# A change to a kernel

A Trainium2 kernel in raw Bass. Each change is traced through the code before it is run; then its result is given, and at the end why.

## The inputs

From the reference program:

~~~python
kernel_name = 'mk_conv_seq_d2_conv_nhwc256_r4_a34858'
~~~

The reference program's inputs, by name, type and shape:

~~~text
x: float32 [16, 16, 16, 64]
L0_conv_w_theta: float32 [64, 8]
L0_conv_w_phi: float32 [64, 8]
L0_conv_w_g: float32 [64, 32]
L0_conv_w_o: float32 [32, 64]
L0_conv_b_o: float32 [64]
L0_conv_sigma: float32 []
L1_conv_W_in: float32 [256, 64]
L1_conv_conv_w: float32 [128, 1, 4]
L1_conv_conv_b: float32 [128]
L1_conv_W_x: float32 [48, 128]
L1_conv_W_dt: float32 [128, 16]
L1_conv_b_dt: float32 [128]
L1_conv_A_log: float32 [128, 16]
L1_conv_Dp: float32 [128]
L1_conv_W_out: float32 [64, 128]
L1_conv_rms_w1: float32 [64]
L1_conv_rms_wf: float32 [64]
L1_conv_ln_w: float32 [64]
L1_conv_ln_b: float32 [64]
~~~

## The kernel

This version passes the check below. Parts that the changes do not touch are left out, as marked.

~~~python
import concourse.bass as bass
from concourse import mybir
from contextlib import ExitStack
F32 = mybir.dt.float32
BF16 = mybir.dt.bfloat16
ALU = mybir.AluOpType
ACT = mybir.ActivationFunctionType
AX = mybir.AxisListType
IMAGES, SIDE, C = 16, 16, 64
L = SIDE * SIDE
POOLED = L // 4
KEY, VAL = C // 8, C // 2
I = 2 * C
N = 16
R = 16
TAPS = 4
DIRS = 4
T = DIRS * L
HALF = T // 2
CHUNKS = L // 128
PADDED = L + 4
EPS = 1e-5
COPIES = 3
SPLIT_ROWS = 32 * COPIES
C_ROW = SPLIT_ROWS
A_RING, H_RING, C_RING = 4, 8, 4
LAG = 3
EXP_LN, SILU = "natural_log_exp_and_others", "silu_and_others"
THETA, PHI, G = 0, 32, 64
class Image:
    def __init__(self, pair, offset):
        self.pair, self.offset = pair, offset
        self.num = 2 * pair + offset
        self.buf = offset % 2
    def __add__(self, d):
        return Image(self.pair, self.offset + d)
def at_least(eng, sem, value):
    if not isinstance(value, int) or value > 0:
        eng.wait_ge(sem, value)
def all_at_least(eng, *waits):
    values = [v if isinstance(v, int) else eng.snap(eng.to_reg(v)) for _, v in waits]
    for (sem, _), value in zip(waits, values):
        at_least(eng, sem, value)
def build(nc, a, out):
    ctx = ExitStack()
    with ctx:
        def sb(name, shape, dt=F32):
            return ctx.enter_context(nc.sbuf_tensor(name, shape, dt))
        def ps(name, shape):
            return ctx.enter_context(nc.psum_tensor(name, shape, F32))
        def sem(name):
            return ctx.enter_context(nc.semaphore(name))
        ident = sb("ident", [128, 128])
# ... lines 54 to 61 left out
        w_conv = sb("w_conv", [128, 2, I])
# ... lines 63 to 66 left out
        diag_d = sb("diag_d", [I, I])
# ... lines 68 to 70 left out
        w_bc = sb("w_bc", [I, C_ROW + N])
# ... lines 72 to 97 left out
        x2 = [sb(f"x2_{q}", [128, L]) for q in range(2)]
# ... lines 99 to 102 left out
        xpad = sb("xpad", [128, DIRS, PADDED])
        u = [sb(f"u_{q}", [I, T]) for q in range(2)]
        gate = [sb(f"gate_{q}", [I, L]) for q in range(2)]
        x2l = [sb(f"x2l_{q}", [128, CHUNKS * C]) for q in range(2)]
# ... lines 107 to 139 left out
        ps_y = ps("ps_y", [128, T])
        ps_w = ps("ps_w", [128, T])
        w0, w1 = ps_w[:, 0:HALF], ps_w[:, HALF:T]
        c_dram = [nc.dram_tensor(f"c_dram_{q}", [N, T], F32, kind="Internal").ap() for q in range(2)]
# ... lines 144 to 151 left out
        qkv_done = sem("qkv_done")
# ... lines 153 to 168 left out
        padded = sem("padded")
        conv_done = sem("conv_done")
# ... lines 171 to 183 left out
        bc_mm = sem("bc_mm")
        hi_done = sem("hi_done")
        c_rows_done = sem("c_rows_done")
# ... lines 187 to 189 left out
        lo_done = sem("lo_done")
        c_stored = sem("c_stored")
        x2l_ps = sem("x2l_ps")
        x2l_done = sem("x2l_done")
# ... lines 194 to 202 left out
        hid_done = sem("hid_done")
# ... lines 204 to 226 left out
        def grid(view):
            return view.rearrange("p (h w) -> p h w", h=SIDE)
# ... lines 229 to 260 left out
        N_LOADS = len(loads) + len(gapped_loads)
        block = ctx.enter_context(nc.Block())
        def program(eng, setup, attend, project, steps, finish):
            setup()
            first = Image(0, 0)
            for part in attend(first):
                part()
            for part in project(first):
                part()
            for part in attend(first + 1):
                part()
            steps(first, None, first + 1, first + 2)
            steps(first + 1, first, first + 2, first + 3)
            with eng.Fori(0, (IMAGES - 4) // 2) as pair:
                for offset in (2, 3):
                    b = Image(pair, offset)
                    steps(b, b + -1, b + 1, b + 2)
            last = Image(0, IMAGES - 1)
            steps(last + -1, last + -2, last, None)
            steps(last, last + -1, None, None)
            for part in finish(last):
                part()
        @block.sync
        def _(sp):
            def setup():
                for dst, src in loads:
                    sp.dma_start(dst, src).then_inc(weights_in, 16)
                sp.wait_ge(gaps_zeroed, 2)
                for dst, src in gapped_loads:
                    sp.dma_start(dst, src).then_inc(weights_in, 16)
            def load_x(j):
                all_at_least(sp, (xb_done, j.num), (qkv_done, j.num))
                sp.wait_ge(weights_ready, 1)
                for half in range(2):
                    sp.dma_start(xt[C * half:C * half + C, :], a["x_t"][j.num, :, :]).then_inc(x_loaded, 16)
            def store_c(j):
                all_at_least(sp, (c_rows_done, j.num + 1), (products, N * (j.num - 1)))
                sp.dma_start(c_dram[j.buf], c_rows[C_ROW:C_ROW + N, :]).then_inc(c_stored, 16)
            def load_c(b, n):
                stored_c = [(c_stored, 16 * (b.num + 1))] if n == 0 else []
                all_at_least(sp, *stored_c, (products, N * b.num + n - C_RING + 1))
                sp.dma_start(c_all[n % C_RING][:, :], c_dram[b.buf][n, :].partition_broadcast(128)
                             ).then_inc(c_loaded[n % C_RING], 16)
            def store_out(j):
                sp.wait_ge(ofin_done, j.num + 1)
                sp.wait_ge(weights_ready, 1)
                sp.dma_start(out[j.num, :, :].rearrange("(k p) c -> p k c", p=128), ofin[:, :, :]
                             ).then_inc(stored, 16)
            def attend(j):
                return [lambda: load_x(j)]
            def project(j):
                return [lambda: store_c(j)]
            def finish(j):
                return [lambda: store_out(j)]
            def steps(b, done, coming, later):
                for n in range(N):
                    load_c(b, n)
                    if n == 8 and later:
                        load_x(later)
                    if n == 14 and coming:
                        store_c(coming)
                    if n == 15 and done:
                        store_out(done)
            program(sp, setup, attend, project, steps, finish)
            sp.wait_ge(stored, 16 * IMAGES)
        @block.tensor
        def _(pe):
            mm = nc.tensor.matmul
            def setup():
                pe.wait_ge(weights_in, 16 * N_LOADS)
                mm(w0[:, 0:I], w_x_dt[:, :], w_dt[:, :], start=True, stop=True).then_inc(step_w_done, 1)
                pe.wait_ge(weights_ready, 1)
            def qkv(j):
                pe.wait_ge(x_loaded, 32 * (j.num + 1))
                at_least(pe, lo_done, j.num)
                mm(w0[:, 0:L], w_qkv[:, :], xt[:, :], start=True, stop=True).then_inc(qkv_done, 1)
            def scores(j):
                pe.wait_ge(pooled_done, j.num + 1)
                for k in range(CHUNKS):
                    mm(w0[:, POOLED * k:POOLED * (k + 1)], theta[:, 128 * k:128 * (k + 1)], phi_p[:, :],
                       start=True, stop=True)
                mm(w0[0:POOLED, 2 * C:4 * C], g_p[:, :], w_o2[:, :], start=True, stop=True
                   ).then_inc(scores_done, 1)
            def attn_turn(j):
                pe.wait_ge(attn_done, j.num + 1)
                pe.wait_ge(gw_done, j.num + 1)
                for k in range(CHUNKS):
                    last = mm(w0[0:POOLED, 128 * k:128 * (k + 1)], attn[:, k, :], ident[:, :], start=True, stop=True)
                last.then_inc(attn_t_ps, 1)
            def attn_out(j):
                pe.wait_ge(attn_t_done, j.num + 1)
                pe.wait_ge(gw_done, j.num + 1)
                mm(w0[:, L:2 * L], gw[:, :], attn_t[:, :], start=True, stop=True).then_inc(o_done, 1)
            def x2_turn(j):
                pe.wait_ge(x2_done, j.num + 1)
                for k in range(CHUNKS):
                    last = mm(w0[:, L + C * k:L + C * (k + 1)], x2[j.buf][0:C, 128 * k:128 * (k + 1)], ident[0:C, 0:C],
                              start=True, stop=True)
                last.then_inc(x2l_ps, 1)
            def mean_square(j):
                pe.wait_ge(x2sq_done, j.num + 1)
                mm(w0[:, 0:L], mean_w[:, :], x2sq[:, :], start=True, stop=True).then_inc(ms_done, 1)
            def conv(j, half):
                pe.wait_ge(padded, 2 * DIRS * j.num + DIRS * (half + 1))
                if half == 0:
                    pe.wait_ge(x2l_done, j.num + 1)
                else:
                    at_least(pe, hid_done, j.num - 1)
                for tap2 in range(2):
                    mm(ps_w[:, HALF * half:HALF * (half + 1)], w_conv[:, tap2, :],
                       xpad[:, 2 * half:2 * half + 2, 2 * tap2:2 * tap2 + L],
                       start=(tap2 == 0), stop=(tap2 == 1)).then_inc(conv_done, 1)
            def gate_proj(j):
                pe.wait_ge(u_done, 2 * j.num + 1)
                mm(w0[:, 0:L], w_gate[:, :], xn[j.buf][:, :], start=True, stop=True).then_inc(gate_mm, 1)
            def step_proj(j):
                pe.wait_ge(gate_done, j.num + 1)
                pe.wait_ge(u_done, 2 * (j.num + 1))
                for half in range(2):
                    last = mm(ps_w[:, HALF * half:HALF * (half + 1)], w_step[:, :],
                              u[j.buf][:, HALF * half:HALF * (half + 1)], start=True, stop=True)
                last.then_inc(step_mm, 1)
            def bc_proj(j):
                pe.wait_ge(relx_done, j.num + 1)
                for half in range(2):
                    last = mm(ps_w[0:C_ROW + N, HALF * half:HALF * (half + 1)], w_bc[:, :],
                              u[j.buf][:, HALF * half:HALF * (half + 1)], start=True, stop=True)
                last.then_inc(bc_mm, 1)
            def b_rest(j, level):
                rows = 32 * (COPIES - level)
                pe.wait_ge(hi_done if level == 1 else mid_done, j.num + 1)
                for half in range(2):
                    last = mm(ps_w[0:rows, HALF * half:HALF * (half + 1)], neg_ident[0:SPLIT_ROWS, 0:rows],
                              b_parts[j.buf][:, HALF * half:HALF * (half + 1)], start=False, stop=True,
                              skip_group_check=True)
                last.then_inc(rest1_mm if level == 1 else rest2_mm, 1)
            def out_proj(j):
                pe.wait_ge(yg_done, DIRS * (j.num + 1))
                if j.offset < IMAGES - 1:
                    pe.wait_ge(lo_done, j.num + 2)
                at_least(pe, hid_done, j.num)
                for d in range(DIRS):
                    for k in range(CHUNKS):
                        m = CHUNKS * d + k
                        last = mm(w1[:, C * m:C * (m + 1)], yg[:, d, 128 * k:128 * (k + 1)], w_out[:, :],
                                  start=True, stop=True)
                last.then_inc(out_mm, 1)
            def spread_b(b, n):
                if n == 0:
                    pe.wait_ge(lo_done, b.num + 1)
                at_least(pe, scans, N * b.num + n - 1)
                for half in range(2):
                    last = mm(ps_b[n % 2][:, HALF * half:HALF * (half + 1)], pick_b[:, n, :],
                              b_parts[b.buf][:, HALF * half:HALF * (half + 1)], start=True, stop=True)
                last.then_inc(b_all_done, 1)
            def skip(b):
                for half in range(2):
                    mm(ps_y[:, HALF * half:HALF * (half + 1)], diag_d[:, :],
                       u[b.buf][:, HALF * half:HALF * (half + 1)], start=False, stop=False)
            def sum_state(b, n):
                pe.wait_ge(products, N * b.num + n + 1)
                if n == 0:
                    at_least(pe, yg_done, DIRS * b.num)
                for half in range(2):
                    last = mm(ps_y[:, HALF * half:HALF * (half + 1)], ident[:, :],
                              state[n % H_RING][:, HALF * half:HALF * (half + 1)],
                              start=(n == 0), stop=(n == N - 1))
                last.then_inc(sums, 1)
            def attend(j):
                return [lambda: qkv(j)]
            def project(j):
                return [lambda g=g: g(j) for g in (scores, attn_turn, attn_out, x2_turn, mean_square)] + [
                    lambda: conv(j, 0), lambda: conv(j, 1), lambda: gate_proj(j), lambda: step_proj(j),
                    lambda: bc_proj(j), lambda: b_rest(j, 1), lambda: b_rest(j, 2)]
            def finish(j):
                return [lambda n=n: sum_state(j, n) for n in range(N - LAG, N)] + [lambda: out_proj(j)]
            def steps(b, done, coming, later):
                spread_b(b, 0)
                for n in range(N):
                    if n < N - 1:
                        spread_b(b, n + 1)
                    if n > LAG:
                        sum_state(b, n - LAG)
                    elif n < LAG and done:
                        sum_state(done, N - LAG + n)
                    if n == 0 and coming:
                        scores(coming)
                    if n == 2 and coming:
                        attn_turn(coming)
                    if n == 3 and coming:
                        attn_out(coming)
                    if n == LAG:
                        sum_state(b, 0)
                    if n == 4 and done:
                        out_proj(done)
                    if n == 5 and coming:
                        x2_turn(coming)
                        mean_square(coming)
                    if n == 6:
                        skip(b)
                    if n in (7, 8) and coming:
                        conv(coming, n - 7)
                    if n == 9 and coming:
                        gate_proj(coming)
                    if n == 10 and coming:
                        step_proj(coming)
                    if n == 11 and coming:
                        bc_proj(coming)
                    if n == 13 and coming:
                        b_rest(coming, 1)
                    if n == 14 and coming:
                        b_rest(coming, 2)
                    if n == 15 and later:
                        qkv(later)
            program(pe, setup, attend, project, steps, finish)
        @block.scalar
        def _(act):
            f = nc.scalar.activation
            def setup():
                act.wait_ge(weights_in, 16 * N_LOADS)
# ... lines 481 to 483 left out
            def add_bias(j):
                act.wait_ge(x_loaded, 32 * (j.num + 1))
                at_least(act, x2_done, j.num)
                f(xb[:, :], xt[:, :], ACT.Identity, bias=sigma_b[:, :]).then_inc(xb_done, 1)
            def softmax_exp(j):
                act.wait_ge(nmax_done, j.num + 1)
                at_least(act, attn_done, j.num)
                for k in range(CHUNKS):
                    last = f(esc[:, k, :], w0[:, POOLED * k:POOLED * (k + 1)], ACT.Exp, bias=nmax[:, k:k + 1],
                             accum_out=esum[:, k:k + 1])
                last.then_inc(esc_done, 1)
            def attn_copy(j):
                act.wait_ge(attn_t_ps, j.num + 1)
                at_least(act, o_done, j.num)
                f(attn_t[:, :], w0[0:POOLED, 0:L], ACT.Copy).then_inc(attn_t_done, 1)
            def square(j):
                act.wait_ge(x2_done, j.num + 1)
                at_least(act, ms_done, j.num)
                f(x2sq[:, :], x2[j.buf][0:C, :], ACT.Square).then_inc(x2sq_done, 1)
            def rms_inverse(j):
                act.wait_ge(ms_done, j.num + 1)
                f(ln1[:, :], w0[:, 0:L], ACT.Ln, bias=eps[:, :]).then_inc(ln1_done, 1)
                at_least(act, xn_done, j.num)
                act.wait_ge(ln1_done, j.num + 1)
                f(rinv1[:, :], ln1[:, :], ACT.Exp, scale=-0.5).then_inc(rinv1_done, 1)
            def pad(j):
                act.wait_ge(xn_done, j.num + 1)
                at_least(act, conv_done, 4 * j.num)
                for d in range(DIRS):
                    f(grid(xpad[0:C, d, 3:3 + L]), ordered(xn[j.buf][0:C, :], d), ACT.Copy).then_inc(padded, 1)
                    f(grid(xpad[C:, d, 2:2 + L]), ordered(xn[j.buf][C:, :], d), ACT.Copy).then_inc(padded, 1)
            def conv_silu(j):
                act.preload_act_table_set(SILU)
                act.wait_ge(conv_done, 4 * j.num + 2)
                at_least(act, sums, N * (j.num - 1))
                at_least(act, du_done, j.num - 1)
                f(u[j.buf][:, 0:HALF], w0, ACT.Silu, bias=conv_b[:, :]).then_inc(u_done, 1)
                act.wait_ge(conv_done, 4 * (j.num + 1))
                f(u[j.buf][:, HALF:T], w1, ACT.Silu, bias=conv_b[:, :]).then_inc(u_done, 1)
            def gate_silu(j):
                act.wait_ge(gate_mm, j.num + 1)
                at_least(act, yg_done, DIRS * (j.num - 1))
                f(gate[j.buf][:, :], w0[:, 0:L], ACT.Silu).then_inc(gate_done, 1)
                act.preload_act_table_set(EXP_LN)
            def softplus_in(j):
                act.wait_ge(step_mm, j.num + 1)
                f(absx[:, :], ps_w[:, :], ACT.Abs, bias=b_dt[:, :]).then_inc(absx_done, 1)
                at_least(act, soft_done, j.num)
                f(relx[:, :], ps_w[:, :], ACT.Relu, bias=b_dt[:, :]).then_inc(relx_done, 1)
            def softplus_exp(j):
                act.wait_ge(absx_done, j.num + 1)
                at_least(act, rest_done, j.num)
                f(expx[:, :], absx[:, :], ACT.Exp, scale=-1.0).then_inc(expx_done, 1)
                act.wait_ge(expx_done, j.num + 1)
                f(onex[:, :], expx[:, :], ACT.Identity, bias=one[:, :]).then_inc(onex_done, 1)
            def softplus_ln(j):
                act.wait_ge(onex_done, j.num + 1)
                f(lnx[:, :], onex[:, :], ACT.Ln).then_inc(lnx_done, 1)
            def b_hi(j):
                act.wait_ge(bc_mm, j.num + 1)
                at_least(act, b_all_done, N * (j.num - 1))
                f(b_parts[j.buf][:, :], ps_w[0:SPLIT_ROWS, :], ACT.Copy).then_inc(hi_done, 1)
            def c_copy(j):
                act.wait_ge(bc_mm, j.num + 1)
                at_least(act, c_stored, 16 * j.num)
                f(c_rows[C_ROW:C_ROW + N, :], ps_w[C_ROW:C_ROW + N, :], ACT.Copy).then_inc(c_rows_done, 1)
            def b_mid(j):
                act.wait_ge(rest1_mm, j.num + 1)
                f(b_parts[j.buf][0:64, :], ps_w[0:64, :], ACT.Copy).then_inc(mid_done, 1)
            def b_lo(j):
                act.wait_ge(rest2_mm, j.num + 1)
                f(b_parts[j.buf][0:32, :], ps_w[0:32, :], ACT.Copy).then_inc(lo_done, 1)
            def decays(b, n):
                if n == 0:
                    act.wait_ge(step_done, b.num + 1)
                at_least(act, scans, N * b.num + n - A_RING + 1)
                f(decay[n % A_RING][:, :, 1:L], step[b.buf][:, :].rearrange("p (d t) -> p d t", d=DIRS)[:, :, 1:L],
                  ACT.Exp, scale=a_neg[:, n:n + 1]).then_inc(decay_done, 1)
            def hid_inverse(j):
                act.wait_ge(hid_done, j.num + 1)
                at_least(act, hln_done, j.num)
                for d in range(DIRS):
                    for k in range(CHUNKS):
                        m = CHUNKS * d + k
                        last = f(hidsq[:, m, :], hid[:, d, C * k:C * (k + 1)], ACT.Square, accum_out=hsum[:, m:m + 1])
                last.then_inc(hsum_done, 1)
                act.wait_ge(hsum_done, j.num + 1)
                f(hln[:, :], hsum[:, :], ACT.Ln, bias=eps[:, :], scale=1.0 / C).then_inc(hln_done, 1)
                act.wait_ge(hln_done, j.num + 1)
                at_least(act, hnorm_done, j.num)
                f(hinv[:, :], hln[:, :], ACT.Exp, scale=-0.5).then_inc(hinv_done, 1)
            def out_inverse(j):
                act.wait_ge(ovar_done, j.num + 1)
                f(oln[:, :], ovar[:, :], ACT.Ln, bias=eps[:, :], scale=1.0 / C).then_inc(oln_done, 1)
                act.wait_ge(oln_done, j.num + 1)
                at_least(act, onorm_done, j.num)
                f(oinv[:, :], oln[:, :], ACT.Exp, scale=-0.5).then_inc(oinv_done, 1)
            def attend(j):
                return []
            def project(j):
                return [lambda g=g: g(j) for g in (
                    add_bias, softmax_exp, attn_copy, square, rms_inverse, pad, conv_silu, gate_silu, softplus_in,
                    softplus_exp, b_hi, c_copy, softplus_ln, b_mid, b_lo)]
            def finish(j):
                return [lambda g=g: g(j) for g in (hid_inverse, out_inverse)]
            def steps(b, done, coming, later):
                for n in range(N):
                    decays(b, n)
                    if n == 3 and coming:
                        add_bias(coming)
                        softmax_exp(coming)
                    if n == 4 and coming:
                        attn_copy(coming)
                    if n == 6 and coming:
                        square(coming)
                    if n == 6 and done:
                        hid_inverse(done)
                    if n == 7 and coming:
                        rms_inverse(coming)
                    if n == 8 and coming:
                        pad(coming)
                    if n == 11 and coming:
                        conv_silu(coming)
                        gate_silu(coming)
                    if n == 12 and done:
                        out_inverse(done)
                    if n == 13 and coming:
                        softplus_in(coming)
                        softplus_exp(coming)
                        b_hi(coming)
                        softplus_ln(coming)
                    if n == 14 and coming:
                        c_copy(coming)
                        b_mid(coming)
                    if n == 15 and coming:
                        b_lo(coming)
            program(act, setup, attend, project, steps, finish)
        @block.gpsimd
        def _(pool):
            tt = nc.gpsimd.tensor_tensor
            def setup():
                nc.gpsimd.memset(w_bc[:, :], 0.0).then_inc(gaps_zeroed, 1)
                nc.gpsimd.memset(xpad[:, :, :], 0.0).then_inc(zeroed, 1)
                for r in range(A_RING):
                    nc.gpsimd.memset(decay[r][:, :, 0:1], 0.0).then_inc(zeroed, 1)
                pool.wait_ge(weights_ready, 1)
            def soft_sum(j):
                pool.wait_ge(lnx_done, j.num + 1)
                pool.wait_ge(relx_done, j.num + 1)
                at_least(pool, step_done, j.num)
                tt(soft[:, :], lnx[:, :], relx[:, :], ALU.add).then_inc(soft_done, 1)
            def soft_add(j):
                pool.wait_ge(soft_done, j.num + 1)
                pool.wait_ge(rest_done, j.num + 1)
                at_least(pool, decay_done, N * (j.num - 1))
                at_least(pool, du_done, j.num - 1)
                tt(step[j.buf][:, :], soft[:, :], lost[:, :], ALU.add).then_inc(step_done, 1)
            def product(b, n):
                pool.wait_ge(scans, N * b.num + n + 1)
                pool.wait_ge(c_loaded[n % C_RING], 16 * ((N // C_RING) * b.num + n // C_RING + 1))
                tt(state[n % H_RING][:, :], state[n % H_RING][:, :], c_all[n % C_RING][:, :], ALU.mult
                   ).then_inc(products, 1)
            def hid_norm(j):
                pool.wait_ge(hinv_done, j.num + 1)
                at_least(pool, osum_done, j.num)
                h8 = hid[:, :, :].rearrange("p d (k c) -> p (d k) c", c=C)
                tt(hnorm[:, :, :], h8, hinv[:, :].unsqueeze(2).broadcast_to([128, DIRS * CHUNKS, C]), ALU.mult
                   ).then_inc(hnorm_done, 1)
            def out_average(j):
                pool.wait_ge(osum_done, j.num + 1)
                at_least(pool, ocen_done, j.num)
                tt(oavg[:, :, :], osum[:, :, :], wf4_rows[:, :].unsqueeze(1).broadcast_to([128, CHUNKS, C]), ALU.mult
                   ).then_inc(oavg_done, 1)
            def out_square(j):
                pool.wait_ge(ocen_done, j.num + 1)
                at_least(pool, ovar_done, j.num)
                tt(osq[:, :, :], ocen[:, :, :], ocen[:, :, :], ALU.mult).then_inc(osq_done, 1)
# ... lines 661 to 671 left out
            def attend(j):
                return []
            def project(j):
                return [lambda g=g: g(j) for g in (soft_sum, soft_add)]
            def finish(j):
                return [lambda g=g: g(j) for g in (hid_norm, out_average, out_square, out_norm)]
            def steps(b, done, coming, later):
                for n in range(N):
                    product(b, n)
                    if n == 7 and done:
                        hid_norm(done)
                    if n == 8 and done:
                        out_average(done)
                    if n == 9 and done:
                        out_square(done)
                    if n == 11 and done:
                        out_norm(done)
                    if n == 12 and coming:
                        soft_sum(coming)
                    if n == 13 and coming:
                        soft_add(coming)
            program(pool, setup, attend, project, steps, finish)
        @block.vector
        def _(dve):
            v = nc.vector
            def setup():
                v.memset(mean_w[:, :], 1.0 / C).then_inc(zeroed, 1)
# ... lines 699 to 715 left out
                dve.wait_ge(zeroed, A_RING + 5)
                v.tensor_copy(w_step[:, :], w0[:, 0:I]).then_inc(weights_ready, 1)
                dve.wait_ge(weights_ready, 1)
            def pool2x2(dst, src):
# ... lines 720 to 722 left out
            def pooling(j):
                dve.wait_ge(qkv_done, j.num + 1)
                at_least(dve, scores_done, j.num)
                pool2x2(phi_p[:, :], w0[PHI:PHI + KEY, 0:L])
                pool2x2(g_p[:, :], w0[G:G + VAL, 0:L])
                v.tensor_copy(theta[:, :], w0[THETA:THETA + KEY, 0:L]).then_inc(pooled_done, 1)
            def row_max(j):
                dve.wait_ge(scores_done, j.num + 1)
                at_least(dve, o_done, j.num)
                v.tensor_copy(gw[:, :], w0[0:POOLED, 2 * C:4 * C]).then_inc(gw_done, 1)
                at_least(dve, esc_done, j.num)
                v.tensor_reduce(nmax[:, :], w0[:, 0:CHUNKS * POOLED].rearrange("p (k m) -> p k m", k=CHUNKS), AX.X,
                                ALU.max, negate=True).then_inc(nmax_done, 1)
            def attn_norm(j):
                dve.wait_ge(esc_done, j.num + 1)
                v.reciprocal(erec[:, :], esum[:, :]).then_inc(erec_done, 1)
                dve.wait_ge(erec_done, j.num + 1)
                at_least(dve, attn_t_ps, j.num)
                v.tensor_tensor(attn[:, :, :], esc[:, :, :], erec[:, :].unsqueeze(2).broadcast_to([128, CHUNKS, POOLED]),
                                ALU.mult).then_inc(attn_done, 1)
            def residual(j):
                dve.wait_ge(o_done, j.num + 1)
                dve.wait_ge(xb_done, j.num + 1)
                at_least(dve, x2l_ps, j.num - 1)
                v.scalar_tensor_tensor(x2[j.buf][:, :], w0[:, L:2 * L], sigma[:, :], xb[:, :], ALU.mult, ALU.add
                                       ).then_inc(x2_done, 1)
            def rms(j):
                dve.wait_ge(rinv1_done, j.num + 1)
                dve.wait_ge(x2_done, j.num + 1)
                at_least(dve, gate_mm, j.num - 1)
                at_least(dve, padded, 2 * DIRS * (j.num - 1))
                v.tensor_tensor(xn[j.buf][:, :], x2[j.buf][:, :], rinv1[:, :], ALU.mult).then_inc(xn_done, 1)
            def soft_rest(j):
                dve.wait_ge(onex_done, j.num + 1)
                at_least(dve, step_done, j.num)
                v.scalar_tensor_tensor(lost[:, :], onex[:, :], 1.0, expx[:, :], ALU.subtract, ALU.subtract, reverse1=True
                                       ).then_inc(rest_done, 1)
            def scan_weight(j):
                dve.wait_ge(step_done, j.num + 1)
                dve.wait_ge(u_done, 2 * (j.num + 1))
                at_least(dve, input_done, N * (j.num - 1))
                v.tensor_tensor(du[j.buf][:, :], step[j.buf][:, :], u[j.buf][:, :], ALU.mult).then_inc(du_done, 1)
            def x2_copy(j):
                dve.wait_ge(x2l_ps, j.num + 1)
                at_least(dve, hid_done, j.num - 1)
                v.tensor_copy(x2l[j.buf][:, :], w0[:, L:L + CHUNKS * C]).then_inc(x2l_done, 1)
            def scan(b, n):
                if n == 0:
                    dve.wait_ge(du_done, b.num + 1)
                dve.wait_ge(b_all_done, N * b.num + n + 1)
                v.tensor_tensor(ps_b[n % 2][:, :], du[b.buf][:, :], ps_b[n % 2][:, :], ALU.mult
                                ).then_inc(input_done, 1)
                dve.wait_ge(input_done, N * b.num + n + 1)
                dve.wait_ge(decay_done, N * b.num + n + 1)
                at_least(dve, sums, N * b.num + n - H_RING + 1)
                v.tensor_tensor_scan(state[n % H_RING][:, :], decay[n % A_RING][:, :, :].rearrange("p d t -> p (d t)"),
                                     ps_b[n % 2][:, :], 0.0, ALU.mult, ALU.add).then_inc(scans, 1)
            def gated(j):
                dve.wait_ge(sums, N * (j.num + 1))
                dve.wait_ge(gate_done, j.num + 1)
                at_least(dve, out_mm, j.num)
                for d in range(DIRS):
                    v.tensor_tensor(grid(yg[:, d, :]), ordered(ps_y[:, L * d:L * (d + 1)], d), grid(gate[j.buf][:, :]),
                                    ALU.mult).then_inc(yg_done, 1)
            def hidden(j):
                dve.wait_ge(out_mm, j.num + 1)
                dve.wait_ge(x2l_done, j.num + 1)
                at_least(dve, hnorm_done, j.num)
                v.tensor_tensor(hid[:, :, :], w1.rearrange("p (d x) -> p d x", d=DIRS),
                                x2l[j.buf][:, :].unsqueeze(1).broadcast_to([128, DIRS, CHUNKS * C]), ALU.add
                                ).then_inc(hid_done, 1)
            def dir_sum(j):
                dve.wait_ge(hnorm_done, j.num + 1)
                at_least(dve, oavg_done, j.num)
                v.tensor_reduce(osum[:, :, :].rearrange("p k c -> p (k c)"),
                                hnorm[:, :, :].rearrange("p (d k) c -> p (k c) d", d=DIRS), AX.X, ALU.add
                                ).then_inc(osum_done, 1)
            def centre(j):
                dve.wait_ge(oavg_done, j.num + 1)
                v.tensor_reduce(omean[:, :], oavg[:, :, :], AX.X, ALU.add).then_inc(omean_done, 1)
                dve.wait_ge(omean_done, j.num + 1)
                at_least(dve, onorm_done, j.num)
                v.scalar_tensor_tensor(ocen[:, :, :], omean[:, :].unsqueeze(2).broadcast_to([128, CHUNKS, C]), -1.0 / C,
                                       oavg[:, :, :], ALU.mult, ALU.add).then_inc(ocen_done, 1)
            def variance(j):
                dve.wait_ge(osq_done, j.num + 1)
                at_least(dve, oln_done, j.num)
                v.tensor_reduce(ovar[:, :], osq[:, :, :], AX.X, ALU.add).then_inc(ovar_done, 1)
            def attend(j):
                return []
            def project(j):
                return [lambda g=g: g(j) for g in (pooling, row_max, attn_norm, residual, rms, x2_copy, soft_rest,
                                                   scan_weight)]
            def finish(j):
                return [lambda g=g: g(j) for g in (gated, hidden, dir_sum, centre, variance)]
            def steps(b, done, coming, later):
                for n in range(N):
                    scan(b, n)
                    if n == 0 and coming:
                        pooling(coming)
                    if n == 1 and coming:
                        row_max(coming)
                    if n == 2 and coming:
                        attn_norm(coming)
                    if n == 3 and done:
                        gated(done)
                    if n == 4 and coming:
                        residual(coming)
                    if n == 5 and done:
                        hidden(done)
                    if n == 6 and coming:
                        rms(coming)
                        x2_copy(coming)
                    if n == 8 and done:
                        dir_sum(done)
                    if n == 9 and done:
                        centre(done)
                    if n == 10 and done:
                        variance(done)
                    if n == 13 and coming:
                        soft_rest(coming)
                    if n == 15 and coming:
                        scan_weight(coming)
            program(dve, setup, attend, project, steps, finish)
def kernel(x, L0_conv_w_theta, L0_conv_w_phi, L0_conv_w_g, L0_conv_w_o, L0_conv_b_o, L0_conv_sigma, L1_conv_W_in,
           L1_conv_conv_w, L1_conv_conv_b, L1_conv_W_x, L1_conv_W_dt, L1_conv_b_dt, L1_conv_A_log, L1_conv_Dp,
           L1_conv_W_out, L1_conv_rms_w1, L1_conv_rms_wf, L1_conv_ln_w, L1_conv_ln_b):
    import numpy as np
    import concourse.bacc as bacc
    from concourse.bass_utils import run_bass_kernel_spmd
    x = np.asarray(x)
    arrays = {
# ... lines 855 to 863 left out
        "onehot": np.tile(np.eye(32, N, dtype=np.float32), (COPIES, 1)),
# ... lines 865 to 867 left out
    aps = {name: nc.dram_tensor(f"in_{name}", v.shape, mybir.dt.from_np(v.dtype), kind="ExternalInput").ap()
           for name, v in arrays.items()}
    out = nc.dram_tensor("out", (IMAGES, L, C), F32, kind="ExternalOutput").ap()
# ... lines 871 to 874 left out
~~~

## The check

Each version is built for the chip and then run in the instruction-level simulator with its race detector on. The run must end, and the outputs must be finite and agree with the reference within bounds. A version can fail by a data race, a semaphore race, a deadlock, NaN or inf, wrong values, a read of memory that it has not written, or a refusal by the build. The simulator fills memory that was never written with NaN and refuses most reads of bytes that still belong to an earlier tile.

## Change 1, to the kernel above

~~~diff
--- before.py
+++ after.py
@@ -24,7 +24,9 @@
 SPLIT_ROWS = 32 * COPIES
 C_ROW = SPLIT_ROWS
 A_RING, H_RING, C_RING = 4, 8, 4
-LAG = 3
+SUM_BEFORE = {6: (1,), 8: (3,), 9: (4,), 13: (8, 9), 15: (12,)}
+SUM_AFTER = {2: (0,), 6: (2,), 9: (5,), 10: (6,), 11: (7,), 13: (10,), 14: (11,)}
+SUM_NEXT = {0: (13,), 1: (14, 15)}
 EXP_LN, SILU = "natural_log_exp_and_others", "silu_and_others"
 THETA, PHI, G = 0, 32, 64
 class Image:
@@ -317,7 +319,7 @@
                     load_c(b, n)
                     if n == 8 and later:
                         load_x(later)
-                    if n == 14 and coming:
+                    if n == 15 and coming:
                         store_c(coming)
                     if n == 15 and done:
                         store_out(done)
@@ -332,7 +334,7 @@
                 pe.wait_ge(weights_ready, 1)
             def qkv(j):
                 pe.wait_ge(x_loaded, 32 * (j.num + 1))
-                at_least(pe, lo_done, j.num)
+                at_least(pe, c_rows_done, j.num)
                 mm(w0[:, 0:L], w_qkv[:, :], xt[:, :], start=True, stop=True).then_inc(qkv_done, 1)
             def scores(j):
                 pe.wait_ge(pooled_done, j.num + 1)
@@ -353,23 +355,22 @@
                 mm(w0[:, L:2 * L], gw[:, :], attn_t[:, :], start=True, stop=True).then_inc(o_done, 1)
             def x2_turn(j):
                 pe.wait_ge(x2_done, j.num + 1)
+                at_least(pe, hid_done, j.num - 1)
                 for k in range(CHUNKS):
-                    last = mm(w0[:, L + C * k:L + C * (k + 1)], x2[j.buf][0:C, 128 * k:128 * (k + 1)], ident[0:C, 0:C],
+                    last = mm(w1[:, C * k:C * (k + 1)], x2[j.buf][0:C, 128 * k:128 * (k + 1)], ident[0:C, 0:C],
                               start=True, stop=True)
                 last.then_inc(x2l_ps, 1)
             def mean_square(j):
                 pe.wait_ge(x2sq_done, j.num + 1)
                 mm(w0[:, 0:L], mean_w[:, :], x2sq[:, :], start=True, stop=True).then_inc(ms_done, 1)
-            def conv(j, half):
-                pe.wait_ge(padded, 2 * DIRS * j.num + DIRS * (half + 1))
-                if half == 0:
-                    pe.wait_ge(x2l_done, j.num + 1)
-                else:
-                    at_least(pe, hid_done, j.num - 1)
-                for tap2 in range(2):
-                    mm(ps_w[:, HALF * half:HALF * (half + 1)], w_conv[:, tap2, :],
-                       xpad[:, 2 * half:2 * half + 2, 2 * tap2:2 * tap2 + L],
-                       start=(tap2 == 0), stop=(tap2 == 1)).then_inc(conv_done, 1)
+            def conv(j, half, tap2):
+                if tap2 == 0:
+                    pe.wait_ge(padded, 2 * DIRS * j.num + DIRS * (half + 1))
+                    if half == 1:
+                        pe.wait_ge(x2l_done, j.num + 1)
+                mm(ps_w[:, HALF * half:HALF * (half + 1)], w_conv[:, tap2, :],
+                   xpad[:, 2 * half:2 * half + 2, 2 * tap2:2 * tap2 + L],
+                   start=(tap2 == 0), stop=(tap2 == 1)).then_inc(conv_done, 1)
             def gate_proj(j):
                 pe.wait_ge(u_done, 2 * j.num + 1)
                 mm(w0[:, 0:L], w_gate[:, :], xn[j.buf][:, :], start=True, stop=True).then_inc(gate_mm, 1)
@@ -380,12 +381,10 @@
                     last = mm(ps_w[:, HALF * half:HALF * (half + 1)], w_step[:, :],
                               u[j.buf][:, HALF * half:HALF * (half + 1)], start=True, stop=True)
                 last.then_inc(step_mm, 1)
-            def bc_proj(j):
+            def bc_proj(j, half):
                 pe.wait_ge(relx_done, j.num + 1)
-                for half in range(2):
-                    last = mm(ps_w[0:C_ROW + N, HALF * half:HALF * (half + 1)], w_bc[:, :],
-                              u[j.buf][:, HALF * half:HALF * (half + 1)], start=True, stop=True)
-                last.then_inc(bc_mm, 1)
+                mm(ps_w[0:C_ROW + N, HALF * half:HALF * (half + 1)], w_bc[:, :],
+                   u[j.buf][:, HALF * half:HALF * (half + 1)], start=True, stop=True).then_inc(bc_mm, 1)
             def b_rest(j, level):
                 rows = 32 * (COPIES - level)
                 pe.wait_ge(hi_done if level == 1 else mid_done, j.num + 1)
@@ -397,7 +396,7 @@
             def out_proj(j):
                 pe.wait_ge(yg_done, DIRS * (j.num + 1))
                 if j.offset < IMAGES - 1:
-                    pe.wait_ge(lo_done, j.num + 2)
+                    pe.wait_ge(c_rows_done, j.num + 2)
                 at_least(pe, hid_done, j.num)
                 for d in range(DIRS):
                     for k in range(CHUNKS):
@@ -413,10 +412,9 @@
                     last = mm(ps_b[n % 2][:, HALF * half:HALF * (half + 1)], pick_b[:, n, :],
                               b_parts[b.buf][:, HALF * half:HALF * (half + 1)], start=True, stop=True)
                 last.then_inc(b_all_done, 1)
-            def skip(b):
-                for half in range(2):
-                    mm(ps_y[:, HALF * half:HALF * (half + 1)], diag_d[:, :],
-                       u[b.buf][:, HALF * half:HALF * (half + 1)], start=False, stop=False)
+            def skip(b, half):
+                mm(ps_y[:, HALF * half:HALF * (half + 1)], diag_d[:, :],
+                   u[b.buf][:, HALF * half:HALF * (half + 1)], start=False, stop=False)
             def sum_state(b, n):
                 pe.wait_ge(products, N * b.num + n + 1)
                 if n == 0:
@@ -427,51 +425,63 @@
                               start=(n == 0), stop=(n == N - 1))
                 last.then_inc(sums, 1)
             def attend(j):
-                return [lambda: qkv(j)]
+                parts = [lambda g=g: g(j) for g in (qkv, scores, attn_turn, attn_out)]
+                return parts if j.offset == 0 else [lambda: spread_b(j + -1, 0)] + parts
             def project(j):
-                return [lambda g=g: g(j) for g in (scores, attn_turn, attn_out, x2_turn, mean_square)] + [
-                    lambda: conv(j, 0), lambda: conv(j, 1), lambda: gate_proj(j), lambda: step_proj(j),
-                    lambda: bc_proj(j), lambda: b_rest(j, 1), lambda: b_rest(j, 2)]
+                return [lambda: mean_square(j), lambda: x2_turn(j),
+                        lambda: conv(j, 0, 0), lambda: conv(j, 0, 1), lambda: conv(j, 1, 0), lambda: conv(j, 1, 1),
+                        lambda: gate_proj(j), lambda: step_proj(j), lambda: bc_proj(j, 0), lambda: bc_proj(j, 1),
+                        lambda: b_rest(j, 1), lambda: b_rest(j, 2)]
             def finish(j):
-                return [lambda n=n: sum_state(j, n) for n in range(N - LAG, N)] + [lambda: out_proj(j)]
+                return [lambda k=k: sum_state(j, k) for n in (0, 1) for k in SUM_NEXT[n]] + [lambda: out_proj(j)]
             def steps(b, done, coming, later):
-                spread_b(b, 0)
                 for n in range(N):
+                    if done:
+                        for k in SUM_NEXT.get(n, ()):
+                            sum_state(done, k)
+                    for k in SUM_BEFORE.get(n, ()):
+                        sum_state(b, k)
+                    if n == 0 and coming:
+                        mean_square(coming)
+                    if n == 1 and coming:
+                        conv(coming, 0, 0)
+                    if n == 2 and done:
+                        out_proj(done)
+                    if n == 3 and coming:
+                        x2_turn(coming)
+                        conv(coming, 0, 1)
+                    if n == 4 and coming:
+                        conv(coming, 1, 0)
+                    if n == 5 and coming:
+                        gate_proj(coming)
+                    if n == 6 and coming:
+                        step_proj(coming)
+                    if n in (8, 9) and coming:
+                        bc_proj(coming, n - 8)
+                    if n == 11 and coming:
+                        b_rest(coming, 2)
+                    if n == 13 and later:
+                        scores(later)
                     if n < N - 1:
                         spread_b(b, n + 1)
-                    if n > LAG:
-                        sum_state(b, n - LAG)
-                    elif n < LAG and done:
-                        sum_state(done, N - LAG + n)
-                    if n == 0 and coming:
-                        scores(coming)
-                    if n == 2 and coming:
-                        attn_turn(coming)
-                    if n == 3 and coming:
-                        attn_out(coming)
-                    if n == LAG:
-                        sum_state(b, 0)
-                    if n == 4 and done:
-                        out_proj(done)
-                    if n == 5 and coming:
-                        x2_turn(coming)
-                        mean_square(coming)
-                    if n == 6:
-                        skip(b)
-                    if n in (7, 8) and coming:
-                        conv(coming, n - 7)
+                    for k in SUM_AFTER.get(n, ()):
+                        sum_state(b, k)
+                    if n == 3:
+                        skip(b, 0)
+                    if n == 4 and coming:
+                        conv(coming, 1, 1)
                     if n == 9 and coming:
-                        gate_proj(coming)
-                    if n == 10 and coming:
-                        step_proj(coming)
-                    if n == 11 and coming:
-                        bc_proj(coming)
-                    if n == 13 and coming:
                         b_rest(coming, 1)
-                    if n == 14 and coming:
-                        b_rest(coming, 2)
+                    if n == 12 and later:
+                        qkv(later)
+                    if n == 13:
+                        skip(b, 1)
+                    if n == 14 and later:
+                        attn_turn(later)
                     if n == 15 and later:
-                        qkv(later)
+                        attn_out(later)
+                    if n == 15 and coming:
+                        spread_b(coming, 0)
             program(pe, setup, attend, project, steps, finish)
         @block.scalar
         def _(act):
@@ -540,11 +550,11 @@
                 act.wait_ge(onex_done, j.num + 1)
                 f(lnx[:, :], onex[:, :], ACT.Ln).then_inc(lnx_done, 1)
             def b_hi(j):
-                act.wait_ge(bc_mm, j.num + 1)
+                act.wait_ge(bc_mm, 2 * (j.num + 1))
                 at_least(act, b_all_done, N * (j.num - 1))
                 f(b_parts[j.buf][:, :], ps_w[0:SPLIT_ROWS, :], ACT.Copy).then_inc(hi_done, 1)
             def c_copy(j):
-                act.wait_ge(bc_mm, j.num + 1)
+                act.wait_ge(bc_mm, 2 * (j.num + 1))
                 at_least(act, c_stored, 16 * j.num)
                 f(c_rows[C_ROW:C_ROW + N, :], ps_w[C_ROW:C_ROW + N, :], ACT.Copy).then_inc(c_rows_done, 1)
             def b_mid(j):
@@ -583,40 +593,40 @@
             def project(j):
                 return [lambda g=g: g(j) for g in (
                     add_bias, softmax_exp, attn_copy, square, rms_inverse, pad, conv_silu, gate_silu, softplus_in,
-                    softplus_exp, b_hi, c_copy, softplus_ln, b_mid, b_lo)]
+                    softplus_exp, b_hi, softplus_ln, b_mid, b_lo, c_copy)]
             def finish(j):
                 return [lambda g=g: g(j) for g in (hid_inverse, out_inverse)]
             def steps(b, done, coming, later):
                 for n in range(N):
                     decays(b, n)
-                    if n == 3 and coming:
+                    if n == 1 and coming:
                         add_bias(coming)
                         softmax_exp(coming)
-                    if n == 4 and coming:
+                    if n == 2 and coming:
                         attn_copy(coming)
-                    if n == 6 and coming:
                         square(coming)
+                        rms_inverse(coming)
+                    if n == 3 and coming:
+                        pad(coming)
                     if n == 6 and done:
                         hid_inverse(done)
-                    if n == 7 and coming:
-                        rms_inverse(coming)
-                    if n == 8 and coming:
-                        pad(coming)
-                    if n == 11 and coming:
+                    if n == 6 and coming:
                         conv_silu(coming)
                         gate_silu(coming)
-                    if n == 12 and done:
-                        out_inverse(done)
-                    if n == 13 and coming:
+                    if n == 7 and coming:
                         softplus_in(coming)
+                    if n == 8 and coming:
                         softplus_exp(coming)
+                    if n == 11 and coming:
                         b_hi(coming)
                         softplus_ln(coming)
+                    if n == 13 and coming:
+                        b_mid(coming)
                     if n == 14 and coming:
+                        b_lo(coming)
                         c_copy(coming)
-                        b_mid(coming)
-                    if n == 15 and coming:
-                        b_lo(coming)
+                    if n == 15 and done:
+                        out_inverse(done)
             program(act, setup, attend, project, steps, finish)
         @block.gpsimd
         def _(pool):
@@ -678,18 +688,18 @@
             def steps(b, done, coming, later):
                 for n in range(N):
                     product(b, n)
-                    if n == 7 and done:
+                    if n == 2 and done:
                         hid_norm(done)
-                    if n == 8 and done:
+                    if n == 4 and done:
                         out_average(done)
-                    if n == 9 and done:
+                    if n == 9 and coming:
+                        soft_sum(coming)
+                    if n == 10 and done:
                         out_square(done)
-                    if n == 11 and done:
+                    if n == 10 and coming:
+                        soft_add(coming)
+                    if n == 13 and done:
                         out_norm(done)
-                    if n == 12 and coming:
-                        soft_sum(coming)
-                    if n == 13 and coming:
-                        soft_add(coming)
             program(pool, setup, attend, project, steps, finish)
         @block.vector
         def _(dve):
@@ -765,7 +775,7 @@
             def x2_copy(j):
                 dve.wait_ge(x2l_ps, j.num + 1)
                 at_least(dve, hid_done, j.num - 1)
-                v.tensor_copy(x2l[j.buf][:, :], w0[:, L:L + CHUNKS * C]).then_inc(x2l_done, 1)
+                v.tensor_copy(x2l[j.buf][:, :], w1[:, 0:CHUNKS * C]).then_inc(x2l_done, 1)
             def scan(b, n):
                 if n == 0:
                     dve.wait_ge(du_done, b.num + 1)
@@ -809,9 +819,9 @@
                 at_least(dve, oln_done, j.num)
                 v.tensor_reduce(ovar[:, :], osq[:, :, :], AX.X, ALU.add).then_inc(ovar_done, 1)
             def attend(j):
-                return []
+                return [lambda g=g: g(j) for g in (pooling, row_max, attn_norm, residual)]
             def project(j):
-                return [lambda g=g: g(j) for g in (pooling, row_max, attn_norm, residual, rms, x2_copy, soft_rest,
+                return [lambda g=g: g(j) for g in (rms, x2_copy, soft_rest,
                                                    scan_weight)]
             def finish(j):
                 return [lambda g=g: g(j) for g in (gated, hidden, dir_sum, centre, variance)]
@@ -819,30 +829,31 @@
                 for n in range(N):
                     scan(b, n)
                     if n == 0 and coming:
-                        pooling(coming)
-                    if n == 1 and coming:
-                        row_max(coming)
-                    if n == 2 and coming:
-                        attn_norm(coming)
-                    if n == 3 and done:
+                        rms(coming)
+                    if n == 1 and done:
                         gated(done)
-                    if n == 4 and coming:
-                        residual(coming)
+                    if n == 2 and done:
+                        hidden(done)
+                    if n == 3 and coming:
+                        x2_copy(coming)
                     if n == 5 and done:
-                        hidden(done)
-                    if n == 6 and coming:
-                        rms(coming)
-                        x2_copy(coming)
-                    if n == 8 and done:
                         dir_sum(done)
-                    if n == 9 and done:
+                    if n == 10 and done:
                         centre(done)
-                    if n == 10 and done:
+                    if n == 11 and coming:
+                        soft_rest(coming)
+                    if n == 12 and done:
                         variance(done)
-                    if n == 13 and coming:
-                        soft_rest(coming)
-                    if n == 15 and coming:
+                    if n == 12 and later:
+                        pooling(later)
+                    if n == 13 and later:
+                        row_max(later)
+                    if n == 14 and later:
+                        attn_norm(later)
+                    if n == 14 and coming:
                         scan_weight(coming)
+                    if n == 15 and later:
+                        residual(later)
             program(dve, setup, attend, project, steps, finish)
 def kernel(x, L0_conv_w_theta, L0_conv_w_phi, L0_conv_w_g, L0_conv_w_o, L0_conv_b_o, L0_conv_sigma, L1_conv_W_in,
            L1_conv_conv_w, L1_conv_conv_b, L1_conv_W_x, L1_conv_W_dt, L1_conv_b_dt, L1_conv_A_log, L1_conv_Dp,
~~~

### Trace

**1. Hunks in order.**
- Constants: `LAG` goes; `SUM_BEFORE`, `SUM_AFTER`, `SUM_NEXT` place `sum_state`.
- SP: `store_c(coming)` moves from n=14 to 15.
- PE `qkv`, `out_proj`: wait on `c_rows_done`, not `lo_done`.
- `x2_turn`: target moves from `w0` to `w1`, with a `hid_done` wait; `x2_copy` reads `w1`.
- `conv`, `bc_proj`, `skip` are split into single matmuls; `bc_mm` now counts 2 per image.
- PE `attend`, `project`, `finish`, `steps`: attention of `later` runs at n=12..15; `spread_b(coming, 0)` closes a step.
- ACT: `b_hi`/`c_copy` wait for 2(j+1); `c_copy` moves after `b_lo`; the trips move.
- Pool: trips move. DVE: `pooling`..`residual` now serve `later`.

**2. Sums.** Order by trip: 0 (after 2), 1 (before 6), 2 (after 6), 3 (before 8), 4 and 5 (around 9), 6, 7, then 8, 9 and 10 at 13, 11 (after 14), 12 (before 15), then 13 | 14, 15 in the next step. All 16 occur once and ascending, so counts on `sums` keep their meaning. `finish` flattens `SUM_NEXT` to 13, 14, 15. The start=True sum 0 precedes `skip(b, 0)` at n=3 and `skip(b, 1)` at n=13; the stop is sum 15. Both skips land inside the group.

**3. State ring.** `scan(b, n)` waits for `sums` ≥ 16b+n-7. Scan 8 needs sum 0 (n=2), scan 9 needs sum 1 (n=6), scan 15 needs sum 7 (n=11), and scan 4 of the next image needs sum 12 (n=15). PE issues each early enough. Scan 5 of the next image needs sum 13, at next n=0.

**4. Does `c_rows_done` stand for `lo_done`?** `qkv(later)` overwrites `w0`, which `b_lo` reads. ACT issues `b_lo` then `c_copy` both in `project` and at n=14. The Trainium skill's TensorE page calls ACT strict FIFO, and its PSUM page says engine-attached updates fire on completion. The increment on `c_copy` therefore follows the read in `b_lo`. Value: later.num = coming.num+1, met by `c_copy(coming)`. `out_proj(done)` wants done+2 = b+1, met by `c_copy(b)` one step earlier. `spread_b` keeps its own `lo_done` wait.

**5. Bank `w1`.** In a middle step PE's first writes are `out_proj(done)` n=2, `x2_turn(coming)` n=3, `conv(coming,1,0)` n=4. `hidden(done)` reads between the first two. With coming=b+1, `at_least(pe, hid_done, j.num - 1)` wants b, which is the increment for image b-1. `x2_copy` reads before `pe.wait_ge(x2l_done, j.num + 1)` lets conv half 1 in. In the first step image 1 wants hid ≥ 0, but PE has already passed `qkv(1)` and its `c_rows_done` wait, so `b_lo(0)` and `c_copy(0)` are over.

**6. Bank `w0`.** `mean_square(coming)` overwrites attention results. It waits for `x2sq_done`, which follows `x2_done`, hence `residual`'s PSUM read. `conv(0,0)` then waits for `padded`, which follows `xn_done`, `rinv1_done` and the Ln read. Between conv (0,0) at n=1 and (0,1) at n=3, does any start=True hit this bank? `out_proj` and `x2_turn` use `w1`, spreads use `ps_b`, sums use `ps_y`: none. Between (1,0) and (1,1) only `spread_b(b,5)` runs. `gate_proj` waits for the first-half Silu; `step_proj` waits for the gate and both Silus.

**7. BC rows.** Both `bc_proj` calls wait for `relx_done`, after both ACT reads of `ps_w`. The two increments give 2(j+1). `b_rest` with start=False follows with no other matmul on either bank. Rank 1 waits for `hi_done`, rank 2 for `mid_done`; `c_copy` reads rows 96..111, which neither writes. Closed by row ranges.

**8. Deadlock, first half of step b.** ACT n=2 `rms_inverse` needs `mean_square` at PE n=0, which needs ACT's `square`, just before it. PE n=1 conv needs `pad` at ACT n=3; `decays(b,3)` wants scans ≥ 16b, already met, and `rms` is at DVE n=0 behind only scan 0, whose spread was issued in the last step. `gated` n=1 needs sum 15, issued before conv. PE n=2 `out_proj` needs `gated`; `hidden` needs `out_proj`; `x2_copy` follows `x2_turn`. Pool `hid_norm` n=2 waits for ACT n=6, where `decays(b,6)` needs scans 3 only. PE `gate_proj` n=5 waits for the same ACT trip; sum 3 at PE n=8 needs product 3, released by then. Pool `out_average` needs `dir_sum`, DVE n=5.

**9. Second half.** PE stops at n=9 in `b_rest(coming,1)` for ACT n=11: `decays(b,11)` needs scans 8, with spread 10 already issued. Sum 5 before it needs product 5, and Pool stops only after product 9. At PE n=11 `b_rest 2` needs ACT n=13, scans 10, available. Pool n=9 `soft_sum` gets `lnx` at ACT n=11; `soft_add` gets `rest_done` at DVE n=11, with spread 11 issued at PE n=10. `variance` n=12 needs `out_square` at Pool n=10, free by then. `qkv(later)` at PE n=12 needs ACT n=14, scans 11; DVE holds 13 before `pooling`. Sums 8, 9 need products 10.

**10. Does `attn_norm(later)` wait on an engine that waits back?** It sits at DVE n=14, while `softmax_exp(later)` is at ACT trip 1 of the next step. `decays(b+1,1)` wants scans ≥ 16b+14; DVE has 16b+15 after `scan(b,14)`. `decays(b+1,0)` wants `step_done` b+2, from Pool n=10. ACT n=15 `out_inverse` wants `variance`, DVE n=12. Next, `attn_copy` is behind `decays(b+1,2)`, which wants 16b+15: met exactly. PE's spread 15 precedes `attn_turn`, so `scan(b,15)` and `residual` proceed. Pool `out_norm` (partly left out) at n=13 needs, if it reads `oinv`, ACT n=15; product 13 is before it, enough for sum 12 and next sum 13. The chain has no cycle.

**11. Start and end.** Start: DVE runs attention of image 1 before scan 0; ACT reaches `softmax_exp(1)` and `attn_copy(1)` behind decays 0..2, whose scan thresholds are nonpositive. SP stores C 0, then loads x 1. `attend(1)` issues `spread_b(0,0)` once. End: b=13 prepares attention of 15, step 14 projects it and issues `spread_b(15,0)`; step 15 has no coming; `finish` issues the last sums and projection.

**12. Reused buffers.** `x2[later.buf]` overwrites image b's: `x2l_ps` ≥ b+1 covers `x2_turn(b)`, and PE ran `mean_square(b)` earlier, so `square(b)` is covered too. `gw`, `esc`, `attn_t` and `theta` keep waits on `o_done`, `attn_done`, `scores_done`. `u`: `sums` ≥ 16b puts both skips of image b-1 before the write. `b_parts`: `b_all_done` ≥ 16b still means all spreads of b-1, since `spread_b(b,0)` is number 16b+1. `lnx` is rewritten after `softplus_in`'s `soft_done` wait. `xt`: `load_x(later)` waits for `add_bias(coming)` at ACT n=1 and `qkv(coming)`. `c_rows` waits for `c_stored`; `store_c` at n=15 precedes the next `load_c`.

**13. Weighing.** No race or cycle was found. `setup`, `ordered`, `pool2x2`, `out_norm` and `kernel` are partly left out and not judged. The riskiest new access is `x2_turn` into `w1`, closed by its `hid_done` wait and conv's `x2l_done` wait; the tightest ordering is `attn_copy(later)` behind 16b+15 scans, met by `scan(b,14)`. The forecast is a pass.

Verdict before the run: it passes the check (chance of passing: 90 in 100).

### Result

The version passed the check.

## Why change 1 passed

A near version failed with a data race:

~~~text
PsumBankConflict: PSUM bank conflict (core 0): Activation READ(ps_w) and the earlier PE WRITE(ps_w) both use PSUM bank 6, partitions 96-127, and nothing orders them: the earlier instruction is PE instruction #91 and engine Activation is only synchronized with PE instructions through #86.
Prior Instruction I-680 :  PE Matmult wait:S[lo_done]>=2 out=[dt.float32@ps_w_set:[[1024, 128], [1, 256]]] in=[dt.float32@xt_set:[[256, 128], [1, 256]], dt.float32@w_qkv_set:[[128, 128], [1, 128]]] start_tensor_calc=True stop_tensor_calc=True tile_size=(128, 128) tile_position=(0, 0)  update:S[qkv_done]++1
[cut]
~~~

From that version to this one (the hunks that bear on the fault; 8 others are left out):

~~~diff
--- before.py
+++ after.py
@@ -335,5 +335,5 @@
             def qkv(j):
                 pe.wait_ge(x_loaded, 32 * (j.num + 1))
-                at_least(pe, lo_done, j.num)
+                at_least(pe, c_rows_done, j.num)
                 mm(w0[:, 0:L], w_qkv[:, :], xt[:, :], start=True, stop=True).then_inc(qkv_done, 1)
             def scores(j):
@@ -398,5 +397,5 @@
                 pe.wait_ge(yg_done, DIRS * (j.num + 1))
                 if j.offset < IMAGES - 1:
-                    pe.wait_ge(lo_done, j.num + 2)
+                    pe.wait_ge(c_rows_done, j.num + 2)
                 at_least(pe, hid_done, j.num)
                 for d in range(DIRS):
@@ -626,5 +625,4 @@
                     if n == 14 and coming:
                         b_lo(coming)
-                    if n == 15 and coming:
                         c_copy(coming)
                     if n == 15 and done:
~~~

The weakest place is bank w0 when `qkv(later)` overwrites it. `c_copy(coming)` still reads `ps_w[C_ROW:C_ROW + N, :]`, rows 96 to 111 of both halves, and this version issues it after `b_lo`. `at_least(pe, c_rows_done, j.num)` makes `qkv(j)` wait for the copy of image j-1. `b_lo` is earlier on ACT's strict FIFO, so that wait covers its read too.

The near version waited on `lo_done` and had `c_copy` at n=15, behind `b_lo` at n=14. `lo_done` could therefore be met with the copy outstanding. Its message names a PE matmul of `xt` and `w_qkv` with `S[lo_done]>=2`, which is `qkv(2)`, against an Activation read of ps_w in bank 6, partitions 96-127. The reader's line is cut; it is likely `c_copy(1)`, since `b_mid` and `b_lo` stop at rows 64 and 32.

`out_proj` writes w1, and its wait changed likewise, but in the printed code `c_copy` is ordered before it anyway: `out_proj(done)` waits for `yg_done` from `gated(done)`, which follows `scan(b, 1)` on DVE, and that scan waits for `decays(b, 1)`, which ACT issues after `c_copy(b)`. No run shows a fault on that pair. In the kernel before change 1, `c_copy` preceded `b_mid` and `b_lo`, so `lo_done` protected it.

The deciding rule, that two engines on one bank and quadrant must be ordered, is in the message and in the Trainium skill's PSUM page.

On a chip. No chip run of this version is shown, and a pass in the simulator leaves that open.

The trace in hindsight. Step 4 decided it through `c_rows_done`, but it tested only the read in `b_lo`; the copy's own read of w0, where the near version failed, was never named as the hazard. Step 7 gives the rows 96..111, yet compares them only with `b_rest`. Step 13 picks `x2_turn` as riskiest, so the real risk was closed only in part. Step 9's "Pool stops only after product 9" holds for the second half, which that step traces, and not for the whole step: `hid_norm` stops Pool after product 2 and `out_average` after product 4, and step 8 traces the release of both. Step 10 guesses about `out_norm`, whose lines are partly left out. The pass settles the doubts about deadlock and about the `w1` reuse in the simulator only.

To carry over. When a change moves a PSUM reader behind the instruction whose semaphore frees the bank, check that the next PE writer's waits cover the last reader, directly or through other waits, and list every reader of that bank by its rows.
